# A change to a kernel

A Trainium2 kernel in raw Bass. Each change is traced through the code before it is run; then its result is given, and at the end why.

## The inputs

The reference program's inputs, by name, type and shape:

~~~text
x: float32 [2, 2048, 512]
ctx_1024: float32 [2, 77, 512]
mask_Bx1x1xS2_ff1: float32 [2, 1, 1, 77]
L0_xattn_wq: float32 [512, 512]
L0_xattn_bq: float32 [512]
L0_xattn_wk: float32 [512, 512]
L0_xattn_bk: float32 [512]
L0_xattn_wv: float32 [512, 512]
L0_xattn_bv: float32 [512]
L0_xattn_wo: float32 [512, 512]
L0_xattn_bo: float32 [512]
L0_ffn_w_q: float32 [512, 2048]
L0_ffn_bn_gamma: float32 [2048]
L0_ffn_bn_beta: float32 [2048]
L0_ffn_keys: float32 [8, 128, 2, 128]
L0_ffn_down_embed: float32 [16384, 512]
L0_ffn_up_embed: float32 [16384, 512]
~~~

## The kernel

This version passes the check below. Parts that the changes do not touch are left out, as marked.

~~~python
from contextlib import ExitStack
import concourse.bass as bass
from concourse import mybir
F32 = mybir.dt.float32
BF16 = mybir.dt.bfloat16
U32 = mybir.dt.uint32
ALU = mybir.AluOpType
ACT = mybir.ActivationFunctionType
AX = mybir.AxisListType
P = 128
B, S, D = 2, 2048, 512
SK, H = 77, 16
HD = D // H
NT = B * S // P
TPB = S // P
KC = D // P
G = 4
GK = G * SK
PH, NK, TOP = 8, 128, 8
NM = 2 * PH
QD = NM * P
NPICK = PH * TOP
LN_EPS = 1e-5
BN_EPS = 1e-5
QSCALE = float(HD) ** -0.5
SCORE_HEADS = [(0, 6), (6, 6), (12, 4)]
NCH = -(-H * SK // P)
CH = 3
FIRST_HEAD = [min(c * P // SK, H - CH) for c in range(NCH)]
VW = CH * HD
CHUNK_GROUPS = [range(c, min(c + 4, NCH)) for c in range(0, NCH, 4)]
NG = len(CHUNK_GROUPS)
SLOTS = 32
# ... lines 34 to 36 left out
RING = 4
def xattn_peer(nc, x, ctxT, mask, wq, bq, wk, bk, wv, bv, v_keep, wo, bo,
               w_q, w_qT, gammaT, betaT, keysT, table, x2_dram, out):
    x_v = x.rearrange("b (t p) d -> (b t) p d", p=P)
    out_v = out.rearrange("b (t p) d -> (b t) p d", p=P)
    with ExitStack() as persistent:
        def maker(stack, block=""):
            def sb(name, shape, dt=F32):
                return stack.enter_context(nc.sbuf_tensor(block + name, shape, dt))
            def ps(name, shape, dt=F32):
                return stack.enter_context(nc.psum_tensor(block + name, shape, dt))
            def sem(name):
                return stack.enter_context(nc.semaphore(block + name))
            return sb, ps, sem
        sb, _, sem = maker(persistent)
        amat = sb("amat", [P, KC, QD])
        flat = amat[:, :, :].rearrange("p c n -> p (c n)")
        attn_w = flat.rearrange("p (w c n) -> p w c n", w=4, c=KC)
        v_pack = flat[:, 3 * KC * D:3 * KC * D + B * NCH * VW]\
            .rearrange("p (b c n) -> p b c n", b=B, c=NCH)
        bias_row = sb("bias_row", [P, QD])
        kbd = [place.rearrange("p (g k) -> p g k", g=G)
               for place in (bias_row[:, 0:G * GK], flat[:, 2 * KC * D:2 * KC * D + G * GK])]
        rows = sb("rows", [P, SLOTS, 2 * D])
        place = rows[:, :, :].rearrange("p s n -> p (s n)")
# ... lines 62 to 69 stand in the diff
        mean_var2 = sb("mean_var2", [P, NT, 2])
        rstd2 = sb("rstd2", [P, NT])
        ones = sb("ones", [1, P])
        minus_half = sb("minus_half", [P, NM])
        w_in = sem("w_in")
        with ExitStack() as first_two:
            sb, _, sem = maker(first_two)
            x_t = sb("x_t", [P, 2, D])
            x_in = [sem(f"x_in{i}") for i in range(2)]
            mask_bias = sb("mask_bias", [P, B * SK])
            bo_b = sb("bo_b", [P, D])
            bq_s = sb("bq_s", [P, KC])
            with ExitStack() as own:
# ... lines 83 to 96 stand in the diff
                kbd, v_pack, mask_bias, bo_b, bq_s, ident, ones, minus_half):
    sb, ps, sem = make
    ctx_sb = sb("ctx_sb", [P, KC, B * SK])
    bk_sb = sb("bk_sb", [P, KC])
    bv_b = sb("bv_b", [SK, D])
# ... lines 102 to 104 left out
    k_ps = ps("k_ps", [P, KC, 512])
    v_ps = [ps(f"v_ps{b}", [SK, D]) for b in range(B)]
# ... lines 107 to 109 left out
    ctx_in, wk_in, wv_in, qo_in = sem("ctx_in"), sem("wk_in"), sem("wv_in"), sem("qo_in")
    bk_in, bv_in, small_in = sem("bk_in"), sem("bv_in"), sem("small_in")
    k_made, v_made, packed = sem("k_made"), sem("v_made"), sem("packed")
    ident_zero, ident_made, repeat_made = sem("ident_zero"), sem("ident_made"), sem("repeat_made")
    kbd_zero, kbd_made, v_biased, mask_step = (sem("kbd_zero"), sem("kbd_made"), sem("v_biased"),
                                               sem("mask_step"))
    with nc.Block() as block:
        @block.sync
        def _(sp):
            sp.dma_start(ctx_sb[:, :, :], ctxT.rearrange("(c p) n -> p c n", p=P)).then_inc(ctx_in, 16)
            sp.dma_start(attn_w[:, 2], wk.rearrange("(c p) n -> p c n", p=P)).then_inc(wk_in, 16)
            sp.dma_start(attn_w[:, 3], wv.rearrange("(c p) n -> p c n", p=P)).then_inc(wv_in, 16)
            sp.dma_start(x_t[:, 0, :], x_v[0]).then_inc(x_in[0], 16)
            sp.dma_start(attn_w[:, 0], wq.rearrange("(c p) n -> p c n", p=P)).then_inc(qo_in, 16)
            sp.dma_start(attn_w[:, 1], wo.rearrange("(c p) n -> p c n", p=P)).then_inc(qo_in, 16)
            sp.wait_ge(qo_in, 32)
        @block.scalar
        def _(act):
            act.dma_start(bk_sb[:, :], bk).then_inc(bk_in, 16)
            act.dma_start(bv_b[:, :], bv.partition_broadcast(SK)).then_inc(bv_in, 16)
            act.dma_start(bq_s[:, :], bq).then_inc(small_in, 16)
            act.dma_start(mask_bias[:, :], mask.partition_broadcast(P)).then_inc(small_in, 16)
            act.dma_start(keep_sb[:, :, :], v_keep).then_inc(small_in, 16)
            act.dma_start(bo_b[:, :], bo.partition_broadcast(P)).then_inc(small_in, 16)
        @block.gpsimd
        def _(pool):
            pool.memset(ident[:, :], 0.0).then_inc(ident_zero, 1)
            pool.memset(minus_half[:, :], -0.5)
            pool.memset(ones[:, :], 1.0)
            pool.wait_ge(ident_zero, 1)
            pool.affine_select(out=ident[:, :], in_=ident[:, :], compare_op=ALU.not_equal, fill=1.0,
                               base=0, pattern=[[-1, P]], channel_multiplier=1)\
                .then_inc(ident_made, 1)
            pool.memset(kbd[0], 0.0).then_inc(kbd_zero, 1)
            pool.wait_ge(k_made, KC)
            pool.memset(kbd[1], 0.0).then_inc(kbd_zero, 1)
        @block.tensor
        def _(pe):
# ... lines 148 to 163 left out
            for i in range(B * NCH):
                b, c = divmod(i, NCH)
                first = c * P % SK
# ... lines 167 to 169 left out
                mm = pe.matmul(pack_ps[:, bank, at:at + VW], tokens[:, first:first + P],
                               v_sb[:, b, head0:head0 + VW], start=True, stop=True)
                if at == (chunks_a_bank - 1) * VW:
                    mm.then_inc(packed, 1)
        @block.vector
        def _(dve):
# ... lines 176 to 181 left out
            for b in range(B):
                dve.wait_ge(kbd_zero, b + 1)
                for r in range(G):
                    head = slice(r * HD, (r + 1) * HD)
                    ins = dve.tensor_tensor(
                        kbd[b][head, :, r * SK:(r + 1) * SK], k_ps[head, :, b * SK:(b + 1) * SK],
                        bk_sb[head, :].unsqueeze(2).to_broadcast([HD, KC, SK]), ALU.add)
            ins.then_inc(kbd_made, 1)
            dve.wait_ge(bv_in, 16)
            for b in range(B):
                dve.wait_ge(v_made, b + 1)
                dve.tensor_tensor(v_sb[:, b, :], v_ps[b][:, :], bv_b[:, :], ALU.add)\
                   .then_inc(v_biased, 1)
            dve.wait_ge(small_in, 64)
            dve.tensor_scalar(bq_s[:, :], bq_s[:, :], QSCALE, None, ALU.mult)
            dve.tensor_scalar(mask_bias[:, :], mask_bias[:, :], -1.0, 1.0, ALU.mult, ALU.add)\
               .then_inc(mask_step, 1)
            dve.wait_ge(mask_step, 1)
            dve.tensor_scalar(mask_bias[:, :], mask_bias[:, :], -1e9, None, ALU.mult)
            for bank in range(KC):
                b, part = divmod(bank, KC // B)
                first = part * chunks_a_bank
                dve.wait_ge(packed, bank + 1)
                some = slice(first, first + chunks_a_bank)
                dve.tensor_tensor(v_pack[:, b, some, :],
# ... lines 207 to 213 stand in the diff
    xn_t = sb("xn_t", [P, D])
    xnT = sb("xnT", [P, KC, P])
    qT = sb("qT", [P, KC, P])
    zeros = sb("zeros", [1, D], BF16)
    prob_pad = sb("prob_pad", [P, 2, NCH * P])
# ... lines 219 to 224 left out
    mean_var = sb("mean_var", [P, 2, 2])
    rstd = sb("rstd", [P, 2, 1])
    var_eps = sb("var_eps", [P, 1])
    var_eps2 = sb("var_eps2", [P, 1])
    mean_var2_t = sb("mean_var2_t", [P, 2])
# ... lines 230 to 267 stand in the diff
            def load_x(t, par):
                wait(sp, "xn_done", t - 1)
                sp.dma_start(x_t[:, par, :], x_v[t]).then_inc(x_in[par], 16)
            def step(s, par, half, has, batch):
                if 1 in has:
                    load_x(s + 1, 1 - par)
                if -3 in has:
                    wait(sp, "x2_done", s - 2)
                    sp.dma_start(x2_dram[s - 3], x2_all[:, bass.ts(s - 3, D)])\
                      .then_inc(x2_out[1 - par], 16)
                if -1 in has:
                    sp.dma_start(xr_t[:, 1 - par, :], x_v[s - 1]).then_inc(xr_in[1 - par], 16)
                if isinstance(s, int) and s < KC:
                    sp.dma_start(wq2[:, s, :], w_q[s * P:(s + 1) * P, :]).then_inc(w_in, 16)
                    some = slice(s * NM // KC, (s + 1) * NM // KC)
                    sp.dma_start(wq2T[:, some, :],
                                 w_qT.rearrange("(m p) n -> p m n", p=P)[:, some, :])\
                      .then_inc(w_in, 16)
            pipeline(sp, step)
            for par in range(2):
                sp.wait_ge(x2_out[par], 16 * (NT // 2))
        @block.gpsimd
        def _(pool):
            def first_rstd(t, par):
                wait(pool, "stats_eps", t + 1)
                pool.tensor_tensor(rstd[:, par, :], var_eps[:, :], minus_half[:, 0:1], ALU.pow)\
                    .then_inc(ev["rstd_done"], 1)
            def step(s, par, half, has, batch):
                if -3 in has:
                    wait(pool, "stats2_eps", s - 2)
                    pool.tensor_tensor(rstd2[:, bass.ds(s - 3, 1)], var_eps2[:, :],
                                       minus_half[:, 0:1], ALU.pow).then_inc(ev["rstd2_done"], 1)
                if 1 in has:
                    first_rstd(s + 1, 1 - par)
                if -1 in has:
# ... lines 303 to 310 stand in the diff
                dve.wait_ge(x_in[par], (half + 1) * 16)
                carry(dve)
                dve.bn_stats(stats[:, :], x_t[:, par, :]).then_inc(ev["stats_done"], 1)
                wait(dve, "stats_done", t + 1)
                carry(dve)
# ... lines 316 to 318 left out
                dve.tensor_scalar(var_eps[:, :], mean_var[:, par, 1:2], LN_EPS, None, ALU.add)\
                   .then_inc(ev["stats_eps"], 1)
            def norm_x(t, par):
                wait(dve, "rstd_done", t + 1)
                wait(dve, "xn_turned", t)
                dve.tensor_scalar(xn_t[:, :], x_t[:, par, :], mean_var[:, par, 0:1],
                                  rstd[:, par, :], ALU.subtract, ALU.mult)\
                   .then_inc(ev["xn_done"], 1)
            def shift_scores(m, par, batch):
# ... lines 328 to 330 left out
                for i, (h0, n) in enumerate(SCORE_HEADS):
                    ins = dve.tensor_tensor(
# ... lines 333 to 335 left out
                ins.then_inc(ev["masked"], 1)
                wait(dve, "masked", m + 1)
                dve.tensor_reduce(smax[:, :], prob[:, par], AX.X, ALU.max).then_inc(ev["max_done"], 1)
                wait(dve, "max_done", m + 1)
                dve.tensor_tensor(prob[:, par], prob[:, par],
                                  smax[:, :].unsqueeze(2).to_broadcast([P, H, SK]),
                                  ALU.subtract).then_inc(ev["shifted"], 1)
            def residual(b, par):
                wait(dve, "wo_done", b + 1)
                wait(dve, "xr_bias", b + 1)
                x2 = x2_all[:, bass.ts(b, D)]
                dve.tensor_tensor(x2, att_ps[:, :], xr_t[:, par, :], ALU.add).then_inc(ev["x2_done"], 1)
# ... lines 348 to 377 left out
            def step(s, par, half, has, batch):
                if -1 in has:
                    shift_scores(s - 1, 1 - par, batch(-1))
                if -3 in has:
                    residual(s - 3, 1 - par)
                if 1 in has:
                    first_stats(s + 1, 1 - par, half + par)
                if -1 in has:
                    sum_exp(s - 1, 1 - par)
                if -2 in has:
                    norm_attention(s - 2, par)
                if 0 in has:
                    scale_q(s)
                if 1 in has:
                    norm_x(s + 1, 1 - par)
# ... lines 393 to 399 left out
        def _(act):
            def copy_probT(b, r):
                wait(act, "probT_turned", b * NG + r + 1)
                wait(act, "att_part", (b - 1) * NG + r + 1)
                n = len(CHUNK_GROUPS[r]) * P
                act.activation(probT[:, r, 0:n], probT_ps[:, r % 2, 0:n], ACT.Copy)\
                   .then_inc(ev["probT_done"], 1)
            def step(s, par, half, has, batch):
                b = s - 2
                if 0 in has:
                    wait(act, "xn_turned", s + 1)
                    wait(act, "q_done", s)
                    act.activation(xnT[:, :, :], turn_ps[:, :, :], ACT.Copy).then_inc(ev["xnT_done"], 1)
                if -1 in has:
                    wait(act, "shifted", s)
                    act.activation(prob[:, 1 - par], prob[:, 1 - par], ACT.Exp)\
                       .then_inc(ev["exp_done"], 1)
                if -2 in has:
                    for r in range(1, NG):
                        copy_probT(b, r)
                    wait(act, "att_turned", b + 1)
                    wait(act, "wo_done", b)
                    act.activation(attT[:, :, :], turn_ps[:, :, :], ACT.Copy).then_inc(ev["attT_done"], 1)
                if -1 in has:
                    copy_probT(s - 1, 0)
            pipeline(act, step)
        @block.tensor
        def _(pe):
# ... lines 428 to 433 left out
            def output(b):
                wait(pe, "attT_done", b + 1)
                for c in range(KC):
                    mm = pe.matmul(att_ps[:, :], attT[:, c, :], attn_w[:, 1, c, :],
                                   start=(c == 0), stop=(c == KC - 1))
                mm.then_inc(ev["wo_done"], 1)
            def turn_prob(b, par, r):
# ... lines 441 to 443 left out
                for i, c in enumerate(CHUNK_GROUPS[r]):
                    mm = pe.transpose(probT_ps[:, r % 2, i * P:(i + 1) * P],
                                      prob_pad[:, par, c * P:(c + 1) * P], ident[:, :])
                mm.then_inc(ev["probT_turned"], 1)
            def values(b, r, batch):
                if r == 0:
                    if isinstance(b, int) and b == 0:
                        wait(pe, "zeros_made", 1)
                    wait(pe, "x2_done", b)
                    pe.matmul(att_ps[:, :], zeros[:, 0:P], zeros[:, :], start=True, stop=False)
                wait(pe, "probT_done", b * NG + r + 1)
                for i, c in enumerate(CHUNK_GROUPS[r]):
                    head0 = FIRST_HEAD[c] * HD
                    mm = pe.matmul(att_ps[:, head0:head0 + VW], probT[:, r, i * P:(i + 1) * P],
                                   v_pack[:, batch, c, :],
                                   start=False, stop=(c == NCH - 1))
                mm.then_inc(ev["att_part"], 1)
            def project(t, j):
                if j == 0:
                    wait(pe, "xnT_done", t + 1)
                    wait(pe, "qT_done", t)
                for c in range(KC):
                    mm = pe.matmul(q_ps[:, j, :], attn_w[:, 0, c, j * P:(j + 1) * P],
                                   xnT[:, c, :], start=(c == 0), stop=(c == KC - 1))
                if j == KC - 1:
                    mm.then_inc(ev["q_done"], 1)
            def turn_attention(b):
                wait(pe, "att_normed", b + 1)
                for c in range(KC):
                    mm = pe.transpose(turn_ps[:, c, :], att[:, c * P:(c + 1) * P], ident[:, :])
                mm.then_inc(ev["att_turned"], 1)
            def score(t, batch):
                wait(pe, "qT_done", t + 1)
                wait(pe, "masked", t)
                for i, (h0, n) in enumerate(SCORE_HEADS):
                    h = h0
                    while h < h0 + n:
                        g, stop = h // G, min(h0 + n, (h // G + 1) * G)
                        mm = pe.matmul(score_ps[:, i, (h - h0) * SK:(stop - h0) * SK], qT[:, g, :],
                                       kbd[batch][:, g, (h - g * G) * SK:(stop - g * G) * SK],
# ... lines 484 to 490 stand in the diff
                if -3 in has:
                    output(s - 3)
                if now:
                    project(s, 0)
                if back2:
                    turn_prob(s - 2, par, 1)
                if now:
                    project(s, 1)
                if back2:
                    values(s - 2, 0, batch(-2))
                    turn_prob(s - 2, par, 2)
                if now:
                    project(s, 2)
                if back2:
                    values(s - 2, 1, batch(-2))
# ... lines 506 to 603 stand in the diff
    X2_RING = 4
    NQ = NM // 4
    gamma = sb("gamma", [P, NM])
    beta = sb("beta", [P, NM])
    var = sb("var", [P, NM])
    mean_q = sb("mean_q", [P, NM])
    rs = sb("rs", [P, NM])
    scale = sb("scale", [P, NM])
    offset = sb("offset", [P, NM])
    more_rows = sb("more_rows", [P, HALF, 2 * D])
    keys_sb = more_rows[:, :, :].rearrange("p s n -> p (s n)")[:, 0:QD]
    def four(n):
        g = n % GROUPS
        return more_rows if g == GROUPS - 1 else rows[:, g * HALF:(g + 1) * HALF, :]
# ... lines 618 to 620 left out
    keys_scaled, offset_wide = xnT[:, 1, 0:2], xnT[:, 1, 2:4]
# ... lines 622 to 633 left out
    expo = sb("expo", [P, PH, TOP])
    esum = sb("esum", [P, PH])
    idx = sb("idx", [P, 2, NPICK], U32)
    prob = sb("prob", [P, 2, NPICK])
# ... lines 638 to 650 stand in the diff
    y_out = [sem(f"y_out{i}") for i in range(2)]
    keys_in = sem("keys_in")
    issued = sem("issued")
# ... lines 654 to 660 stand in the diff
    def ring(t, par, half):
        return (half % 2) * 2 + par
    def run(step):
        for t in range(NT):
            step(t, t % 2, t // 2, min(3, NT - 1 - t), t == 0)
    with nc.Block() as block:
        @block.sync
        def _(sp):
            sp.dma_start(gamma[:, :], gammaT).then_inc(keys_in, 16)
            sp.dma_start(beta[:, :], betaT).then_inc(keys_in, 16)
            sp.dma_start(keys_sb[:, :], keysT).then_inc(keys_in, 16)
            def load(t, par, half):
                sp.dma_start(x2_t[:, bass.ts(ring(t, par, half), D)], x2_dram[t])\
                  .then_inc(x2_in[par], 16)
            def store(t, par, half):
# ... lines 676 to 685 left out
            with sp.Fori(0, NT // 2 - 2) as half:
                for par in range(2):
# ... lines 688 to 692 left out
                    sp.wait_ge(y_out[par], (half + 1) * 16)
# ... lines 694 to 700 left out
        def _(pool):
            pool.iota(iota_u[:, :], pattern=[[1, TOP]], base=0, channel_multiplier=0)\
                .then_inc(ev["consts"], 1)
            for q in range(NM // 4):
                some = slice(4 * q, 4 * q + 4)
                wait(pool, "var_eps", q + 1)
                pool.tensor_tensor(rs[:, some], var[:, some], minus_half[:, some], ALU.pow)\
                    .then_inc(ev["rs_done"], 1)
            for n in range(NT * HALVES):
                t, j = divmod(n, HALVES)
                if j % (HALVES // 2) == 0:
                    wait(pool, "idx_done", t * 2 + j // (HALVES // 2) + 1)
                if n >= GROUPS:
                    wait(pool, "up_done", n + 1 - GROUPS)
                if n == 6:
                    wait(pool, "amat_done", NM)
                pool.sem_inc(issued, 1)
                for k in range(HALF):
                    at = j * HALF + k
                    pool.indirect_dma_start(
                        four(n)[:, k, :], None, table[:, :],
                        bass.IndirectOffsetOnAxis(ap=idx[:, t % 2, at:at + 1], axis=0))\
                        .then_inc(row_in[n % GROUPS], 16)
        @block.vector
        def _(dve):
            def fold(q):
                some = slice(4 * q, 4 * q + 4)
                wait(dve, "rs_done", q + 1)
                dve.wait_ge(keys_in, 48)
                dve.tensor_tensor(scale[:, some], rs[:, some], gamma[:, some], ALU.mult)\
                   .then_inc(ev["scale_made"], 1)
                wait(dve, "scale_made", q + 1)
                wait(dve, "mean_done", 4 * q + 4)
                dve.tensor_tensor(offset[:, some], mean_q[:, some], scale[:, some], ALU.mult)\
                   .then_inc(ev["offset_made"], 1)
                wait(dve, "offset_made", q + 1)
                dve.tensor_tensor(offset[:, some], beta[:, some], offset[:, some], ALU.subtract)\
                   .then_inc(ev["offset_done"], 1)
            def norm_queries(q):
                wait(dve, "raw_done", q + 1)
                wait(dve, "scored", q - 1)
                wait(dve, "offset_done", q + 1)
                for i in range(4):
                    m = 4 * q + i
                    at = slice((q % 2 * 4 + i) * P, (q % 2 * 4 + i + 1) * P)
# ... lines 746 to 753 stand in the diff
                    dve.tensor_tensor_reduce(junk, y_ps[:, m % 2, :], wq2T[:, m, :], 1.0,
# ... lines 755 to 766 stand in the diff
                        fold(m // 4 - 1)
            def normed_into(out, t, par, half):
                return dve.tensor_scalar(
                    out, x2_t[:, bass.ts(ring(t, par, half), D)],
                    mean_var2[:, bass.ds(t, 1), 0:1].rearrange("p a b -> p (a b)"),
                    rstd2[:, bass.ds(t, 1)], ALU.subtract, ALU.mult)
            def norm(t, par, half):
                dve.wait_ge(x2_in[par], (half + 1) * 16)
                wait(dve, "turned", t)
                normed_into(xn[:, :], t, par, half).then_inc(ev["xn_done"], 1)
            def norm_again(t, par, half):
                return normed_into(xn_ps[:, par, :], t, par, half)
            HH = PH // 2
            def top_values(q):
                for i in range(4):
                    m = 4 * q + i
                    ins = dve.max(top_s[:, m * TOP:(m + 1) * TOP],
                                  score_ps[:, q % 2, i * NK:(i + 1) * NK])
                return ins
            def top_places(q):
                for i in range(4):
                    m = 4 * q + i
                    h = m // 2
                    ins = dve.max_index(top_i[:, h // HH, m % 2, h % HH, :],
# ... lines 791 to 800 left out
            def pair_best(d):
                for i in range(HH):
                    ins = dve.max(best[:, d * HH + i, :], flat_sums[:, i, :])
                return ins
            def pair_places(d):
                for i in range(HH):
                    h = d * HH + i
                    ins = dve.max_index(best_i[:, h * TOP:(h + 1) * TOP], best[:, h, :],
# ... lines 809 to 1002 left out
        def _(act):
            def turned(t, par):
                wait(act, "turned", t + 1)
                wait(act, "scored", (t - 1) * NQ)
                act.activation(xnT[:, par], turn_ps[:, :, :], ACT.Copy).then_inc(ev["xnT_done"], 1)
# ... lines 1008 to 1012 left out
            def sums_of_products(t, j):
                for k in range(HALF):
                    down = four(t * HALVES + j)[:, k, 0:D]
                    ins = act.activation(down, down, ACT.Copy, accum_out=hid[:, j % RING, k:k + 1])
                ins.then_inc(ev["summed"], 1)
            def step(t, par, half, more, first):
                for j in range(HALVES):
                    if first and j == 0:
                        wait(act, "multiplied", 1)
                    else:
                        wait(act, "coef_done", t * HALVES + j)
                    sums_of_products(t, j)
                    wait(act, "summed", t * HALVES + j + 1)
                    act.activation(act_h[:, j % RING, :], hid[:, j % RING, :], ACT.Gelu_apprx_tanh)\
                       .then_inc(ev["gelu_done"], 1)
                    if j in (1, 8, 10) and more >= 2:
                        seed((1, 8, 10).index(j) + 1)
                    if j == 15 and more >= 3:
                        seed(0)
# ... lines 1032 to 1037 stand in the diff
                wait(act, "a_done", m - 1)
                act.activation(keys_scaled[:, m % 2, :], keys_sb[:, m * P:(m + 1) * P], ACT.Copy,
                               scale=scale[:, m:m + 1]).then_inc(ev["scaled"], 1)
            def widen_offset(m):
                wait(act, "offset_done", m // 4 + 1)
                wait(act, "bias_done", m - 1)
                act.activation(offset_wide[:, m % 2, :], ident[:, :], ACT.Identity, scale=0.0,
                               bias=offset[:, m:m + 1]).then_inc(ev["offset_wide"], 1)
# ... lines 1046 to 1050 left out
            for m in range(NM):
                wait(act, "a_done", m + 1)
                act.activation(amat[:, :, m * P:(m + 1) * P],
                               y_ps[:, m % 2, :].rearrange("p (c n) -> p c n", c=KC), ACT.Copy)\
                   .then_inc(ev["amat_done"], 1)
                if m % 4 == 3:
                    q = m // 4
                    wait(act, "bias_done", m + 1)
                    act.activation(bias_row[:, q * 512:(q + 1) * 512], bias_ps[:, :], ACT.Copy)\
                       .then_inc(ev["bias_kept"], 1)
# ... lines 1061 to 1066 left out
            wait(act, "bias_kept", NQ)
            wait(act, "flagged", 2)
# ... lines 1069 to 1074 left out
            act.activation(ident_ps, ident[:, :], ACT.Copy).then_inc(ev["ident_kept"], 1)
            run(step)
        @block.tensor
        def _(pe):
            def queries_times_cov():
                pe.wait_ge(w_in, 32 * KC)
# ... lines 1081 to 1086 stand in the diff
                    mm.then_inc(ev["yw_done"], 1)
            def raw_queries(q):
                wait(pe, "xnT_done", 1)
                wait(pe, "normed", 4 * (q - 1))
                for i in range(4):
                    m = 4 * q + i
                    for c in range(KC):
                        mm = pe.matmul(q_ps[:, q % 2, i * P:(i + 1) * P],
                                       wq2[:, c, m * P:(m + 1) * P], xnT[:, 0, c, :],
                                       start=(c == 0), stop=(c == KC - 1))
                mm.then_inc(ev["raw_done"], 1)
            def first_scores(q):
                pe.wait_ge(keys_in, 48)
                wait(pe, "topped", q - 1)
                for i in range(4):
# ... lines 1102 to 1104 left out
                    mm = pe.matmul(score_ps[:, q % 2, i * P:(i + 1) * P], q_norm[:, at],
                                   keys_sb[:, m * P:(m + 1) * P], start=True, stop=True)
                mm.then_inc(ev["scored"], 1)
            def score_matrix(m):
                wait(pe, "offset_wide", m + 1)
                if m % 4 == 0:
                    wait(pe, "bias_kept", m // 4)
                mm = pe.matmul(bias_ps[:, (m % 4) * P:(m % 4 + 1) * P], offset_wide[:, m % 2, :],
                               keys_sb[:, m * P:(m + 1) * P], start=True, stop=True)
                mm.then_inc(ev["bias_done"], 1)
                wait(pe, "scaled", m + 1)
                wait(pe, "var_done", min(NM, NM - 1 + m))
                wait(pe, "amat_done", m - 1)
                for c in range(KC):
                    mm = pe.matmul(y_ps[:, m % 2, c * P:(c + 1) * P],
                                   wq2T[:, m, c * P:(c + 1) * P],
                                   keys_scaled[:, m % 2, :], start=True, stop=True)
                mm.then_inc(ev["a_done"], 1)
            def turn(t):
                wait(pe, "xn_done", t + 1)
                wait(pe, "xnT_done", t)
                for c in range(KC):
                    mm = pe.transpose(turn_ps[:, c, :], xn[:, c * P:(c + 1) * P], ident[:, :])
                mm.then_inc(ev["turned"], 1)
            def flag(q):
                wait(pe, "topped", q + 3)
                pe.matmul(score_ps[:, q, :], ident[:, :], amat[:, 0, 0:512], start=True, stop=True)\
                  .then_inc(ev["flagged"], 1)
            def score(t, par, q, c):
# ... lines 1134 to 1137 left out
                mm = pe.matmul(score_ps[:, q % 2, :], xnT[:, par, c, :],
                               amat[:, c, q * 512:(q + 1) * 512], start=False, stop=(c == KC - 1),
                               skip_group_check=True)
                if c == KC - 1:
                    mm.then_inc(ev["scored"], 1)
            def step(t, par, half, more, first):
                chunk_at = {0: 0, 2: 1, 8: 2, 11: 3}
                for j in range(HALVES):
                    if j == 14 and more >= 3:
                        turn(t + 3)
                    if more >= 2:
                        for c in range(2):
                            if j in chunk_at:
                                score(t + 2, par, chunk_at[j], c)
                            if j - 1 in chunk_at:
                                score(t + 2, par, chunk_at[j - 1], 2 + c)
                    if j == 0:
                        wait(pe, "y_done", t - 1)
                    wait(pe, "diag_done", t * HALVES + j + 1)
                    for k in range(HALF):
                        mm = pe.matmul(out_ps[:, par, :], diag[:, j % RING, k, :],
                                       four(t * HALVES + j)[:, k, D:2 * D],
                                       start=(j == 0 and k == 0),
# ... lines 1161 to 1166 stand in the diff
                if q > 0:
                    first_scores(q - 1)
            first_scores(NQ - 1)
            for m in range(NM):
                score_matrix(m)
            wait(pe, "amat_done", NM)
# ... lines 1173 to 1179 left out
            run(step)
def chunk_columns(np):
    keep = np.zeros((P, NCH, VW), np.float32)
    for c, first in enumerate(FIRST_HEAD):
# ... lines 1184 to 1187 left out
def kernel(x, ctx_1024, mask_Bx1x1xS2_ff1, L0_xattn_wq, L0_xattn_bq, L0_xattn_wk, L0_xattn_bk,
# ... lines 1189 to 1197 left out
    w_q = by_head(a["L0_ffn_w_q"])
# ... lines 1199 to 1218 left out
    x2_dram = nc.dram_tensor("x2_dram", (NT, P, D), F32, kind="Internal").ap()
# ... lines 1220 to 1223 left out
~~~

## The check

Each version is built for the chip and then run in the instruction-level simulator with its race detector on. The run must end, and the outputs must be finite and agree with the reference within bounds. A version can fail by a data race, a semaphore race, a deadlock, NaN or inf, wrong values, a read of memory that it has not written, or a refusal by the build. The simulator fills memory that was never written with NaN and refuses most reads of bytes that still belong to an earlier tile.

## Change 1, to the kernel above

~~~diff
--- before.py
+++ after.py
@@ -62,8 +62,10 @@
         x2_all = place[:, 0:NT * D]
         wq2 = place[:, NT * D:NT * D + KC * QD].rearrange("p (c n) -> p c n", c=KC)
         wq2T = place[:, NT * D + KC * QD:NT * D + 2 * KC * QD].rearrange("p (m n) -> p m n", m=NM)
-        cov = place[:, 0:KC * D].rearrange("p (c n) -> p c n", c=KC)
-        mu_row = place[:, KC * D:(KC + 1) * D]
+        cov = amat[:, :, QD - D:QD]
+        mu_row = bias_row[:, QD - D:QD]
+        xsum = bias_row[:, G * GK:G * GK + D]
+        inv_tokens = bias_row[:, G * GK + D:G * GK + D + P]
         junk = place[:, (KC + 1) * D:(KC + 2) * D]
         q_norm = place[:, (KC + 2) * D:(KC + 4) * D]
         ident = sb("ident", [P, P])
@@ -83,14 +85,14 @@
                 setup_block(nc, maker(own, "setup_"), ctxT, mask, wq, bq, wk, bk, wv, bv, v_keep, wo,
                             bo, x_v, x_t, x_in, attn_w, kbd, v_pack, mask_bias, bo_b, bq_s, ident,
                             ones, minus_half)
+            _, ps, _ = maker(persistent)
+            banks = ps("banks", [P, 8, 512])
             with ExitStack() as own:
-                attention_block(nc, maker(own, "attention_"), x_v, x_t, x_in, x2_dram, w_q, w_qT, attn_w, kbd,
+                attention_block(nc, maker(own, "attention_"), banks, xsum, inv_tokens, x_v, x_t, x_in, x2_dram, w_q, w_qT, attn_w, kbd,
                                 v_pack, mask_bias, bo_b, bq_s, ident, minus_half, x2_all,
                                 mean_var2, rstd2, wq2, wq2T, w_in)
         with ExitStack() as own:
-            norm_block(nc, maker(own, "norm_"), x2_all, mean_var2, rstd2, cov, mu_row)
-        with ExitStack() as own:
-            expert_block(nc, maker(own, "expert_"), table, x2_dram, out_v, keysT, gammaT, betaT,
+            expert_block(nc, maker(own, "expert_"), banks, table, x2_dram, out_v, keysT, gammaT, betaT,
                          rows, wq2, wq2T, cov, mu_row, junk, q_norm, amat, bias_row, ones,
                          ident, minus_half, mean_var2, rstd2, w_in)
 def setup_block(nc, make, ctxT, mask, wq, bq, wk, bk, wv, bv, v_keep, wo, bo, x_v, x_t, x_in, attn_w,
@@ -207,7 +209,7 @@
                                   pack_ps[:, bank, 0:chunks_a_bank * VW]
                                   .rearrange("p (c n) -> p c n", n=VW),
                                   keep_sb[:, some, :], ALU.mult)
-def attention_block(nc, make, x_v, x_t, x_in, x2_dram, w_q, w_qT, attn_w, kbd, v_pack, mask_bias, bo_b, bq_s,
+def attention_block(nc, make, banks, xsum, inv_tokens, x_v, x_t, x_in, x2_dram, w_q, w_qT, attn_w, kbd, v_pack, mask_bias, bo_b, bq_s,
                     ident, minus_half, x2_all, mean_var2, rstd2, wq2, wq2T, w_in):
     sb, ps, sem = make
     xr_t = sb("xr_t", [P, 2, D])
@@ -230,38 +232,38 @@
     smax = sb("smax", [P, H])
     ssum = sb("ssum", [P, H])
     rsum = sb("rsum", [P, 2, H])
-    score_ps = ps("score_ps", [P, len(SCORE_HEADS), 512])
-    probT_ps = ps("probT_ps", [P, 2, 512])
-    turn_ps = ps("turn_ps", [P, KC, P])
-    q_ps = ps("q_ps", [P, KC, P])
-    att_ps = ps("att_ps", [P, D])
+    score_ps = banks[:, 0:len(SCORE_HEADS), :]
+    q_ps = banks[:, 3, :].rearrange("p (c n) -> p c n", c=KC)
+    probT_ps = banks[:, 4:6, :]
+    turn_ps = banks[:, 6, :].rearrange("p (c n) -> p c n", c=KC)
+    att_ps = banks[:, 7, :]
     xr_in = [sem(f"xr_in{i}") for i in range(2)]
     x2_out = [sem(f"x2_out{i}") for i in range(2)]
     names = """stats_done stats_aggr stats_eps rstd_done xn_done xn_turned xnT_done q_done qT_done
         score_done masked max_done shifted exp_done sum_done rsum_done probT_turned probT_done
         att_part att_normed att_turned attT_done wo_done xr_bias x2_done stats2_done stats2_aggr
-        stats2_eps rstd2_done mean_var2_kept zeros_made tick""".split()
+        stats2_eps rstd2_done mean_var2_kept zeros_made xn2_done xsum_done sums_ready tick""".split()
     ev = {n: sem(n) for n in names}
     def wait(eng, name, count):
         if not isinstance(count, int) or count > 0:
             eng.wait_ge(ev[name], count)
     def carry(eng):
         eng.sem_inc(ev["tick"], 1)
+    def straight(steps, step):
+        for s in steps:
+            has = {i for i in range(-4, 2) if 0 <= s + i < NT}
+            step(s, s % 2, s // 2, has, lambda i, s=s: (s + i) // TPB)
     def pipeline(eng, step):
-        def straight(steps):
-            for s in steps:
-                has = {i for i in range(-3, 2) if 0 <= s + i < NT}
-                step(s, s % 2, s // 2, has, lambda i, s=s: (s + i) // TPB)
         after = 0
         for batch in range(B):
             first = batch * TPB // 2 + (2 if batch == 0 else 1)
             end = (batch + 1) * TPB // 2 - (0 if batch + 1 < B else 1)
-            straight(range(after, 2 * first))
+            straight(range(after, 2 * first), step)
             with eng.Fori(first, end) as half:
                 for par in range(2):
-                    step(half * 2 + par, par, half, set(range(-3, 2)), lambda i, batch=batch: batch)
+                    step(half * 2 + par, par, half, set(range(-4, 2)), lambda i, batch=batch: batch)
             after = 2 * end
-        straight(range(after, NT + 3))
+        straight(range(after, NT + 3), step)
     with nc.Block() as block:
         @block.sync
         def _(sp):
@@ -303,8 +305,24 @@
                     pool.wait_ge(xr_in[1 - par], (half + par) * 16)
                     pool.tensor_tensor(xr_t[:, 1 - par, :], xr_t[:, 1 - par, :], bo_b[:, :],
                                        ALU.add).then_inc(ev["xr_bias"], 1)
+                if -4 in has:
+                    norm_x2(s - 4, par, half - 2)
+            def norm_x2(t, par, half):
+                x2 = x2_all[:, bass.ts(t, D)]
+                wait(pool, "rstd2_done", t + 1)
+                wait(pool, "mean_var2_kept", t + 1)
+                pool.wait_ge(x2_out[par], (half + 1) * 16)
+                pool.tensor_scalar(x2, x2, mean_var2[:, bass.ds(t, 1), 0:1].rearrange("p a b -> p (a b)"),
+                                   rstd2[:, bass.ds(t, 1)], ALU.subtract, ALU.mult)\
+                    .then_inc(ev["xn2_done"], 1)
+                wait(pool, "xn2_done", t + 1)
+                wait(pool, "xsum_done", t)
+                pool.tensor_tensor(xsum, xsum, x2, ALU.add).then_inc(ev["xsum_done"], 1)
+            pool.memset(xsum, 0.0)
+            pool.memset(inv_tokens, 1.0 / (NT * P)).then_inc(ev["sums_ready"], 1)
+            wait(pool, "sums_ready", 1)
             first_rstd(0, 0)
-            pipeline(pool, step)
+            straight(range(NT + 4), step)
         @block.vector
         def _(dve):
             def first_stats(t, par, half):
@@ -484,7 +502,20 @@
                                        start=True, stop=True)
                         h = stop
                 mm.then_inc(ev["score_done"], 1)
+            moments_left = list(range(NT))
+            def second_moments(tiles, first=False):
+                if first:
+                    wait(pe, "masked", NT)
+                    wait(pe, "qT_done", NT)
+                for _ in range(tiles):
+                    t = moments_left.pop(0)
+                    wait(pe, "xn2_done", t + 1)
+                    x2 = x2_all[:, bass.ts(t, D)]
+                    for j in range(KC):
+                        pe.matmul(banks[:, j, j * P:D], x2[:, j * P:(j + 1) * P], x2[:, j * P:D],
+                                  start=(t == 0), stop=(t == NT - 1))
             def step(s, par, half, has, batch):
+                draining = isinstance(s, int) and s >= NT
                 now, back2 = 0 in has, -2 in has
                 if now:
                     turn_x(s)
@@ -506,98 +537,23 @@
                     values(s - 2, 2, batch(-2))
                 if now:
                     project(s, 3)
+                if draining and s < NT + 2:
+                    second_moments(2, first=(s == NT))
                 if back2:
                     turn_attention(s - 2)
+                if draining and s < NT + 2:
+                    second_moments(2)
                 if -1 in has:
                     turn_prob(s - 1, 1 - par, 0)
                 if now:
                     score(s, batch(0))
             pipeline(pe, step)
-def norm_block(nc, make, x2_all, mean_var2, rstd2, cov, mu_row):
-    sb, ps, sem = make
-    xn2_t = sb("xn2_t", [P, 2, D])
-    xsum = sb("xsum", [P, D])
-    inv_tokens = sb("inv_tokens", [P, P])
-    shift = sb("shift", [P, KC, D])
-    mu = sb("mu", [P, KC])
-    neg_mu = sb("neg_mu", [P, KC])
-    cov_ps = ps("cov_ps", [P, KC, D])
-    mu_row_ps = ps("mu_row_ps", [P, D])
-    mu_ps = ps("mu_ps", [P, KC])
-    ev = {n: sem(n) for n in """xn2_made cov_part xsum_done consts mu_done mu_copied neg_mu_done
-        shift_done cov_made pool_chain""".split()}
-    def wait(eng, name, count):
-        if not isinstance(count, int) or count > 0:
-            eng.wait_ge(ev[name], count)
-    def tiles(eng, step):
-        step(0, 0, True, False)
-        step(1, 1, False, False)
-        with eng.Fori(1, NT // 2 - 1) as half:
-            for par in range(2):
-                step(half * 2 + par, par, False, False)
-        step(NT - 2, 0, False, False)
-        step(NT - 1, 1, False, True)
-    with nc.Block() as block:
-        @block.gpsimd
-        def _(pool):
-            pool.memset(xsum[:, :], 0.0).then_inc(ev["pool_chain"], 1)
-            pool.memset(inv_tokens[:, :], 1.0 / (NT * P)).then_inc(ev["consts"], 1)
-            wait(pool, "pool_chain", 1)
-            def step(t, par, first, final):
-                wait(pool, "xn2_made", t + 1)
-                wait(pool, "xsum_done", t)
-                pool.tensor_tensor(xsum[:, :], xsum[:, :], xn2_t[:, par, :], ALU.add)\
-                    .then_inc(ev["xsum_done"], 1)
-            tiles(pool, step)
-        @block.tensor
-        def _(pe):
-            def step(t, par, first, final):
-                wait(pe, "xn2_made", t + 1)
-                for j in range(KC):
-                    mm = pe.matmul(cov_ps[:, j, j * P:D], xn2_t[:, par, j * P:(j + 1) * P],
-                                   xn2_t[:, par, j * P:D], start=first, stop=final)
-                mm.then_inc(ev["cov_part"], 1)
-            tiles(pe, step)
+            second_moments(len(moments_left) - 1)
+            wait(pe, "x2_done", NT)
             wait(pe, "xsum_done", NT)
-            wait(pe, "consts", 1)
-            pe.matmul(mu_row_ps[:, :], inv_tokens[:, :], xsum[:, :], start=True, stop=True)
-            for c in range(KC):
-                mm = pe.matmul(mu_ps[:, c:c + 1], xsum[:, c * P:(c + 1) * P], inv_tokens[:, 0:1],
-                               start=True, stop=True)
-            mm.then_inc(ev["mu_done"], 1)
-        @block.scalar
-        def _(act):
-            wait(act, "neg_mu_done", 1)
-            for j in range(KC):
-                act.activation(shift[:, j, j * P:D], mu_row_ps[:, j * P:D], ACT.Copy,
-                               scale=neg_mu[:, j:j + 1]).then_inc(ev["shift_done"], 1)
-            act.activation(mu_row, mu_row_ps[:, :], ACT.Copy)
-        @block.vector
-        def _(dve):
-            def step(t, par, first, final):
-                wait(dve, "cov_part", t - 1)
-                wait(dve, "xsum_done", t - 1)
-                dve.tensor_scalar(xn2_t[:, par, :], x2_all[:, bass.ts(t, D)],
-                                  mean_var2[:, bass.ds(t, 1), 0:1].rearrange("p a b -> p (a b)"),
-                                  rstd2[:, bass.ds(t, 1)], ALU.subtract, ALU.mult)\
-                   .then_inc(ev["xn2_made"], 1)
-            tiles(dve, step)
-            wait(dve, "mu_done", 1)
-            dve.tensor_copy(mu[:, :], mu_ps[:, :]).then_inc(ev["mu_copied"], 1)
-            wait(dve, "mu_copied", 1)
-            dve.tensor_scalar(neg_mu[:, :], mu[:, :], -1.0, None, ALU.mult)\
-               .then_inc(ev["neg_mu_done"], 1)
-            wait(dve, "cov_part", NT)
-            for j in range(KC):
-                wait(dve, "shift_done", j + 1)
-                dve.scalar_tensor_tensor(out=cov[:, j, j * P:D], in0=cov_ps[:, j, j * P:D],
-                                         scalar=1.0 / (NT * P), in1=shift[:, j, j * P:D],
-                                         op0=ALU.mult, op1=ALU.add).then_inc(ev["cov_made"], 1)
-            for j in range(KC - 1):
-                wait(dve, "cov_made", j + 1)
-                dve.tensor_scalar(cov[:, j, (j + 1) * P:D], cov[:, j, (j + 1) * P:D], 2.0, None,
-                                  ALU.mult)
-def expert_block(nc, make, table, x2_dram, out_v, keysT, gammaT, betaT, rows, wq2, wq2T, cov,
+            pe.matmul(att_ps, inv_tokens, xsum, start=True, stop=True)
+            second_moments(1)
+def expert_block(nc, make, banks, table, x2_dram, out_v, keysT, gammaT, betaT, rows, wq2, wq2T, cov,
                  mu_row, junk, q_norm, amat, bias_row, ones, ident, minus_half, mean_var2, rstd2,
                  w_in):
     sb, ps, sem = make
@@ -638,13 +594,13 @@
     hid = sb("hid", [P, RING, HALF])
     act_h = sb("act_h", [P, RING, HALF])
     coef = sb("coef", [P, RING, HALF])
-    score_ps = ps("score_ps", [P, 2, 512])
-    turn_ps = ps("turn_ps", [P, KC, P])
-    xn_ps = ps("xn_ps", [P, 2, D])
-    out_ps = ps("out_ps", [P, 2, D])
+    score_ps = banks[:, 0:2, :]
+    turn_ps = banks[:, 2, :].rearrange("p (c n) -> p c n", c=KC)
+    bias_ps = banks[:, 3, :]
+    out_ps = banks[:, 4:6, :]
+    xn_ps = banks[:, 6:8, :]
     y_ps = out_ps
     q_ps = xn_ps
-    bias_ps = ps("bias_ps", [P, 512])
     ident_ps = bias_ps[:, 0:P]
     row_in = [sem(f"row_in{i}") for i in range(GROUPS)]
     x2_in = [sem(f"x2_in{i}") for i in range(2)]
@@ -654,7 +610,8 @@
     ev = {n: sem(n) for n in """xn_done turned xnT_done scored seeded topped early_done shifted
         exp_done idx_done multiplied summed ident_kept gelu_done coef_done diag_done up_done y_done consts yw_done var_done
         mean_done var_eps rs_done scale_made offset_made offset_done raw_done normed scaled bias_done
-        bias_kept a_done amat_done flagged offset_wide""".split()}
+        bias_kept a_done amat_done flagged offset_wide cov_kept cov_doubled mu_kept
+        squared""".split()}
     def wait(eng, name, count):
         if not isinstance(count, int) or count > 0:
             eng.wait_ge(ev[name], count)
@@ -746,8 +703,14 @@
                     dve.tensor_scalar(q_norm[:, at], q_ps[:, q % 2, i * P:(i + 1) * P],
                                       scale[:, m:m + 1], offset[:, m:m + 1], ALU.mult, ALU.add)\
                        .then_inc(ev["normed"], 1)
+            def own_blocks():
+                for j in range(KC):
+                    dve.tensor_scalar(cov[:, j, j * P:(j + 1) * P], banks[:, j, j * P:(j + 1) * P],
+                                      1.0 / (NT * P), None, ALU.mult).then_inc(ev["cov_kept"], 1)
             def query_moments():
+                own_blocks()
                 dve.wait_ge(w_in, 32 * KC)
+                wait(dve, "mu_kept", 1)
                 for m in range(NM):
                     wait(dve, "yw_done", m + 1)
                     wait(dve, "mean_done", m)
@@ -755,12 +718,18 @@
                                              0.0, ALU.mult, ALU.add, var[:, m:m + 1])\
                        .then_inc(ev["var_done"], 1)
                     wait(dve, "var_done", m + 1)
-                    if m % 4 == 3:
-                        dve.tensor_scalar(var[:, m - 3:m + 1], var[:, m - 3:m + 1], BN_EPS, None,
-                                          ALU.add).then_inc(ev["var_eps"], 1)
                     dve.tensor_tensor_reduce(junk, mu_row, wq2T[:, m, :], 1.0, 0.0,
                                              ALU.mult, ALU.add, mean_q[:, m:m + 1])\
                        .then_inc(ev["mean_done"], 1)
+                    if m % 4 == 3:
+                        some = slice(m - 3, m + 1)
+                        wait(dve, "mean_done", m + 1)
+                        dve.tensor_tensor(scale[:, some], mean_q[:, some], mean_q[:, some], ALU.mult)\
+                           .then_inc(ev["squared"], 1)
+                        wait(dve, "squared", m // 4 + 1)
+                        dve.scalar_tensor_tensor(out=var[:, some], in0=var[:, some], scalar=BN_EPS,
+                                                 in1=scale[:, some], op0=ALU.add, op1=ALU.subtract)\
+                           .then_inc(ev["var_eps"], 1)
                     if m == 1:
                         norm(0, 0, 0)
                     if m % 4 == 1 and m > 4:
@@ -1032,6 +1001,10 @@
                         turned(t + 3, 1 - par)
                     if j == 7 and more >= 1:
                         exponents()
+            for j in range(KC - 1):
+                act.activation(cov[:, j, (j + 1) * P:D], banks[:, j, (j + 1) * P:D], ACT.Copy,
+                               scale=2.0 / (NT * P)).then_inc(ev["cov_doubled"], 1)
+            act.activation(mu_row, banks[:, 7, :], ACT.Copy).then_inc(ev["mu_kept"], 1)
             turned(0, 0)
             def scale_keys(m):
                 wait(act, "offset_done", m // 4 + 1)
@@ -1081,6 +1054,9 @@
                 for m in range(NM):
                     wait(pe, "var_done", m - 1)
                     for j in range(KC):
+                        if m == 0:
+                            wait(pe, "cov_kept", j + 1)
+                            wait(pe, "cov_doubled", min(j + 1, KC - 1))
                         mm = pe.matmul(y_ps[:, m % 2, j * P:D], wq2[:, j, m * P:(m + 1) * P],
                                        cov[:, j, j * P:D], start=(j == 0), stop=(j == KC - 1),
                                        skip_group_check=True)
@@ -1161,6 +1137,7 @@
                                        stop=(j == HALVES - 1 and k == HALF - 1))
                     mm.then_inc(ev["up_done"], 1)
             queries_times_cov()
+            wait(pe, "mu_kept", 1)
             turn(0)
             for q in range(NQ):
                 raw_queries(q)
~~~

### Trace

**Step 1. Hunks in order.**
- Placement: `cov` moves to `amat[:, :, 1536:2048]`, `mu_row` to `bias_row[:, 1536:2048]`, `xsum` to `bias_row` 1232..1744 and `inv_tokens` to 1744..1872.
- - Driver: one persistent PSUM tensor `banks` of 8 banks replaces the per-block PSUM tensors of the attention and expert blocks; `norm_block` is gone.
- Attention PSUM: score 0-2, q 3, probT 4-5, turn 6, att 7. New semaphores are `xn2_done`, `xsum_done` and `sums_ready`. `straight` is hoisted, and offset -4 added.
- Pool: `norm_x2` normalises `x2_all` in place and adds into `xsum`; Pool now runs `straight(range(NT + 4), step)`.
- PE: `second_moments` accumulates into banks 0-3, and the column mean goes into bank 7.
- Expert: banks are renamed. DVE `own_blocks` and ACT `cov_doubled` / `mu_kept` evacuate them. The variance becomes E[y²] minus mean², and PE gains waits.

**Step 2. Space and overlays.** `G*GK` = 4*308 = 1232, so `xsum` and `inv_tokens` end at 1872, inside 2048 and clear of `kbd[0]`. `mu_row` overlaps both, but it is written only in the expert block, after the attention block's last matmul. `cov` for chunk c is flat c*2048+1536, which is `attn_w[:, c, 3]`, dead by then. `banks` takes 8 x 2 KiB, all of PSUM, once the setup stack has closed. It fits.

**Step 3. Do later writes hit `cov` or `mu_row` too soon?** ACT writes amat columns 1536 and up at m = 12, after `a_done` 13, issued by PE behind every `queries_times_cov` matmul. MATMULs complete in program order. `bias_row` 1536.. is written at q = 3, after `bias_done` 16, which needs `offset_wide`, `offset_done` 4, and so `mean_done` 16. Both overlays hold.

**Step 4. PE drain.** At s = 32, `second_moments(2, first=True)` waits `masked` 32 and `qT_done` 32. DVE gives the first at the head of its step 32, the second in its step 31, so banks 0-3 are free. Tiles go 2+2 at s = 32, 2+2 at s = 33, then 23, then 1: total 32. `start` is true at t = 0 and `stop` at t = 31, one group per bank. The PSUM page of the Trainium skill says `first_mm` clears the bits of the whole bank; no other group is open in banks 0-3. Bank 7 is reused after `x2_done` 32 and `xsum_done` 32. Pool reaches s = 35, hence tile 31. No cycle appears.

**Step 5. Pool `norm_x2` indices.** At s = 4 the call is `norm_x2(0, 0, 0)`, at s = 21 `norm_x2(17, 1, 8)`, at s = 35 `norm_x2(31, 1, 15)`. Each waits `x2_out[par]` for 16, 144 and 256. SP stores tile s-3 on `x2_out[1 - par]`, the tile's own parity, so the counts agree. `rstd2_done` and `mean_var2_kept` order the statistics; the increment of the latter is in left-out lines.

**Step 6. Can another store supply that count?** Before the change `x2_out` was waited only for its total at the end. Now Pool waits for intermediate values. Take tile 4: Pool step 8 waits `x2_out[0]` >= 48. Store 4 is issued in SP step 7; store 6, on the same semaphore, in SP step 9. Is store 6 held until Pool has passed its wait?
- SP step 9 waits `xn_done` 9 and `x2_done` 7, with no wait on `x2_out`.
- `x2_done` 7 is DVE `residual(6)`, which waits `wo_done` 7 and `xr_bias` 7. Pool gives `xr_bias` 7 in its step 7.
- DVE has by then finished its step 8, including `norm_x(9)`, which needs `rstd_done` 10. Pool gives that in step 8 through `first_rstd(9)`, which stands before `norm_x2(4)` in the same step. `rstd2_done` for tile 5 also stands before it.
- Later Pool results, `rstd_done` 11 included, serve `norm_x(10)`, after `residual(6)` in DVE's step 9.
- `xn2_done` and `xsum_done` are waited by no other engine before PE's drain.

So no chain reaches from Pool's wait for store 4 to the issue of store 6.

**Step 7. Consequence.** The DMA page of the Trainium skill says that completion is not FIFO per issuing engine, and that two in-flight DMAs sharing a semaphore can meet a wait through the later one's increments. With stores 0 and 2 done the count is 32; were 4 and 6 in flight together, partial increments of both could reach 48 while store 4 still reads `x2_all`, and Pool would then overwrite those bytes. `x_in` differs: `load_x(t)` waits `xn_done` t-1, so the tile two back was consumed first. `xr_in` is likewise held by `x2_done`. The next same-parity store is not held behind Pool's new wait in that way.

**Step 8. Pool constants.** `sums_ready` sits on the second memset only. The `xsum` memset precedes it on Pool, and each core serves its own partitions in order. PE reads `inv_tokens` behind `xsum_done` 32. This holds.

**Step 9. Expert evacuation.** DVE reads `banks[:, j, j*P:(j+1)*P]` for j = 0..3 while ACT reads `banks[:, j, (j+1)*P:D]` for j = 0..2. The columns are disjoint but bank and quadrants are the same, and both streams begin at once with no wait between them. The PSUM page says ScalarE-read with VectorE-read on one bank x quadrant collides. This is a second suspect, a bank conflict, if the checker counts two reads; it comes later than step 6.

**Step 10. Remaining expert lines.** PE waits `cov_kept` 4 and `cov_doubled` 3 during m = 0, before `turn(0)` writes bank 2, and `mu_kept` before q = 1 writes bank 7. `y_ps` uses banks 4-5, separate from the moments. `scale` is scratch until `fold`, which waits `rs_done` behind `var_eps`. Doubling the off-diagonal by `2.0 / (NT * P)` and subtracting mean² gives the same variance. Values agree.

**Step 11. Weighing.** Indices, values, space and progress hold. The earliest suspect is Pool's intermediate wait on `x2_out[par]`, with the next same-parity store not held behind it; the ACT/DVE bank sharing follows. The forecast is a semaphore race, with a bank conflict as runner-up. The doubt is whether the detector orders DMAs of one queue.

Verdict before the run: it fails with a semaphore race (chance of passing: 27 in 100).

### Result

The version failed with a data race.

~~~text
PsumBankConflict: PSUM bank conflict (core 0): DVE READ(banks) and the earlier Activation READ(banks) both use PSUM bank 0, partitions 0-31, and nothing orders them: the earlier instruction is Activation instruction #199 and engine DVE is only synchronized with Activation instructions through #198.
Prior Instruction I-16378 : ACT Activation out=[dt.float32@amat_set+1664:[[8192, 128], [1, 384]]] in=[dt.float32@banks_set+128:[[4096, 128], [1, 384]], 0, 0.00048828125, 0] func=ActivationFunctionType.Copy  update:S[expert_cov_doubled]++1
Current Instruction I-10171 : DVE TensorScalarPtr out=[dt.float32@amat_set+1536:[[8192, 128], [1, 128]]] in=[dt.float32@banks_set:[[4096, 128], [1, 128]], 0.000244140625] op0=AluOpType.mult reverse0=False op1=AluOpType.bypass reverse1=False apply_transpose=False is_tensor_scalar_addr=False is_scalar_tensor_tensor=False is_tensor_tensor_scan=False negate_second_output=False  update:S[expert_cov_kept]++1
~~~

## Trying a fix

Step 9 found this fault: the prior read is ACT's `cov_doubled` copy at j = 0, columns 128 to 511, and the current one is `own_blocks` at j = 0, columns 0 to 127. DVE knows ACT only through #198, not #199. Each shared bank needs one order; `cov_kept` can supply it.

~~~diff
--- before.py
+++ after.py
@@ -1003,4 +1003,5 @@
                         exponents()
             for j in range(KC - 1):
+                wait(act, "cov_kept", j + 1)
                 act.activation(cov[:, j, (j + 1) * P:D], banks[:, j, (j + 1) * P:D], ACT.Copy,
                                scale=2.0 / (NT * P)).then_inc(ev["cov_doubled"], 1)
~~~

ACT now enters banks 0, 1 and 2 only after DVE has left each; bank 3 is DVE's alone and bank 7 ACT's. `own_blocks` waits for nothing, so no cycle appears in printed lines. No count or space changes. The doubt of steps 6 and 7 about `x2_out` remains, though the first run passed the attention block without naming it. That is the main risk. Chance of passing: 66 in 100.

The patched version passed the check.

The pass confirms that ACT waiting on `cov_kept` before each shared bank closes the conflict; the patched version was not run on a chip. This cures the fault. It gives up the overlap of the two engines' reads of one bank, while DVE may still read bank j + 1 as ACT reads bank j. PE's own `cov_kept` waits for j = 0..2 are now implied by `cov_doubled` and could go. The pass shows no report on the `x2_out` wait.

## Why change 1 failed

The deciding rule comes from the Trainium skill's PSUM page: two engines may not access one bank and quadrant together, reads included, and disjoint columns do not help.

Before the change, DVE read `cov_ps` and `mu_ps` and ACT read `mu_row_ps`, three separate PSUM tensors, so the two engines shared no bank.

A chip would be harmed too whenever the streams overlap: the page reports `PSUM_COLLISION` with status 1004 and wrong data.

The trace in hindsight. Step 9 found the pair but left it hanging on "if the checker counts two reads", and step 11 ranked it second. The page cited in step 9 already states that such reads collide, and no wait orders the two streams, so the fault followed from that rule.

Steps 6 and 7 took the lead with a semaphore race on `pool.wait_ge(x2_out[par], (half + 1) * 16)`, though step 11 left open whether the detector orders DMAs of one queue. Neither run reported it, and the patched version passed with that wait unchanged.

Step 2 omitted that `cov` chunk 3, flat 7680..8191, also overlays `v_pack`, which ends at 8064. That is harmless, because `v_pack` is dead by then.

To carry over. When a change splits the evacuation of PSUM between ScalarE and VectorE, list the bank and quadrant of each access, TensorE's writes included, and require that a wait, direct or through other engines, or an all-engine barrier orders any two engines that share one, even for two reads of disjoint columns. Rank such a pair above a race that depends on how a DMA queue is modelled.
